# Reordering the aggregation, gate products and state update across engines, with separate semaphores for new and moved node states

A Trainium2 kernel in raw Bass, reviewed for correctness before it was run.

## The reference

~~~python
import numpy as np
import jax
import jax.numpy as jnp
def _softmax(x, axis=-1):
    return jax.nn.softmax(x, axis=axis)
def _gelu(x):
    return jax.nn.gelu(x, approximate=True)
def _silu(x):
    return jax.nn.silu(x)
def _sigmoid(x):
    return jax.nn.sigmoid(x)
def _layernorm(x, axis=-1, eps=1e-05):
    m = jnp.mean(x, axis=axis, keepdims=True)
    v = jnp.var(x, axis=axis, keepdims=True)
    return (x - m) / jnp.sqrt(v + eps)
def _scatter_add(tgt, idx, src, axis=0):
    return tgt.at[idx].add(src)
def _segment_sum(src, seg, n):
    return jax.ops.segment_sum(src, seg, n)
kernel_name = 'mk_adj_preln_d1_adj_r2_3c8eb3'
def setup_inputs(seed: int=0):
    np.random.seed(seed)
    _w = jnp.asarray
    def _rec_inputs():
        import jax
        import jax.numpy as jnp
        _gk = jax.random.key(seed)
        x = 7.22e-05 + 1 * jax.random.normal(jax.random.fold_in(_gk, 1), (32, 256, 256), jnp.float32)
        _a = jax.random.bernoulli(jax.random.fold_in(_gk, 2), 0.015625, (256, 256))
        _a = jnp.logical_or(_a, jnp.swapaxes(_a, -1, -2))
        _a = jnp.logical_or(_a, jnp.eye(256, dtype=bool))
        _af = _a.astype(jnp.float32)
        _af = _af * jax.random.uniform(jax.random.fold_in(_gk, 3), (256, 256), jnp.float32, 0.05, 0.00390622)
        adj = _af
        return (x, adj)
    x, adj = _rec_inputs()
    def _L0_gnn_setup():
        import jax, jax.numpy as jnp
        import numpy as np
        B, N, D, T = (64, 128, 256, 3)
        def _lin(v, W, b):
            return jnp.einsum('...i,oi->...o', v, W) + b
        key = jax.random.key(seed)
        ks = jax.random.split(key, 12)
        s2 = 1.0 / np.sqrt(2 * D)
        s1 = 1.0 / np.sqrt(D)
        return {'x': jax.random.normal(ks[0], (B, N, D), jnp.float32), 'in_mat': jax.random.uniform(ks[1], (N, N), jnp.float32) / N, 'out_mat': jax.random.uniform(ks[2], (N, N), jnp.float32) / N, 'w3_w': jax.random.normal(ks[3], (D, 2 * D), jnp.float32) * s2, 'w3_b': jnp.zeros((D,), jnp.float32), 'u3_w': jax.random.normal(ks[4], (D, D), jnp.float32) * s1, 'u3_b': jnp.zeros((D,), jnp.float32), 'w4_w': jax.random.normal(ks[5], (D, 2 * D), jnp.float32) * s2, 'w4_b': jnp.zeros((D,), jnp.float32), 'w5_w': jax.random.normal(ks[6], (D, 2 * D), jnp.float32) * s2, 'w5_b': jnp.zeros((D,), jnp.float32), 'u5_w': jax.random.normal(ks[7], (D, D), jnp.float32) * s1, 'u5_b': jnp.zeros((D,), jnp.float32)}
    _L0_gnn_all = _L0_gnn_setup()
    _L0_gnn_in = {k: v for k, v in _L0_gnn_all.items() if k in ('w3_w', 'w3_b', 'u3_w', 'u3_b', 'w4_w', 'w4_b', 'w5_w', 'w5_b', 'u5_w', 'u5_b')}
    del _L0_gnn_all
    return {'x': x, 'adj': adj, 'L0_gnn_w3_w': _L0_gnn_in['w3_w'], 'L0_gnn_w3_b': _L0_gnn_in['w3_b'], 'L0_gnn_u3_w': _L0_gnn_in['u3_w'], 'L0_gnn_u3_b': _L0_gnn_in['u3_b'], 'L0_gnn_w4_w': _L0_gnn_in['w4_w'], 'L0_gnn_w4_b': _L0_gnn_in['w4_b'], 'L0_gnn_w5_w': _L0_gnn_in['w5_w'], 'L0_gnn_w5_b': _L0_gnn_in['w5_b'], 'L0_gnn_u5_w': _L0_gnn_in['u5_w'], 'L0_gnn_u5_b': _L0_gnn_in['u5_b']}
def reference(x, adj, L0_gnn_w3_w, L0_gnn_w3_b, L0_gnn_u3_w, L0_gnn_u3_b, L0_gnn_w4_w, L0_gnn_w4_b, L0_gnn_w5_w, L0_gnn_w5_b, L0_gnn_u5_w, L0_gnn_u5_b):
    import jax
    import jax.numpy as jnp
    def _L0_gnn_ref(x, in_mat, out_mat, w3_w, w3_b, u3_w, u3_b, w4_w, w4_b, w5_w, w5_b, u5_w, u5_b):
        import jax, jax.numpy as jnp
        import numpy as np
        B, N, D, T = (64, 128, 256, 3)
        def _lin(v, W, b):
            return jnp.einsum('...i,oi->...o', v, W) + b
        h = x
        for _ in range(T):
            a_in = jnp.einsum('nm,bmd->bnd', in_mat, h)
            a_out = jnp.einsum('nm,bmd->bnd', out_mat, h)
            av = jnp.concatenate([a_in, a_out], axis=-1)
            z = jax.nn.sigmoid(_lin(av, w3_w, w3_b) + _lin(h, u3_w, u3_b))
            r = jax.nn.sigmoid(_lin(av, w4_w, w4_b) + _lin(h, u3_w, u3_b))
            hv = jnp.tanh(_lin(av, w5_w, w5_b) + _lin(r * h, u5_w, u5_b))
            h = (1.0 - z) * h + z * hv
        return h
    h = jnp.maximum(_layernorm(x, axis=-1), 0.0)
    x = x + _L0_gnn_ref(h, adj, adj, L0_gnn_w3_w, L0_gnn_w3_b, L0_gnn_u3_w, L0_gnn_u3_b, L0_gnn_w4_w, L0_gnn_w4_b, L0_gnn_w5_w, L0_gnn_w5_b, L0_gnn_u5_w, L0_gnn_u5_b)
    return x
_drawn_inputs = setup_inputs
def setup_inputs(seed=0):
    import zlib
    import numpy as np
    out = dict(_drawn_inputs(seed))
    spreads = {'L0_gnn_w3_b': (0.0, 0.586),
     'L0_gnn_u3_b': (0.0, 0.511),
     'L0_gnn_w4_b': (0.0, 0.8),
     'L0_gnn_w5_b': (0.0, 0.1),
     'L0_gnn_u5_b': (0.0, 0.1)}
    factors = {'L0_gnn_w4_w': 6.146}
    for name, (base, spread) in spreads.items():
        noise = np.random.default_rng([zlib.crc32(name.encode()), seed]).standard_normal(out[name].shape)
        drawn = base * np.exp(spread * noise) if base else spread * noise
        out[name] = jnp.asarray(drawn.astype(out[name].dtype))
    for name, factor in factors.items():
        out[name] = (out[name] * factor).astype(out[name].dtype)
    return out
~~~

## The kernel before

This version passed the check below.

~~~python
from contextlib import ExitStack
import concourse.bass as bass
from concourse import mybir
F32 = mybir.dt.float32
F32R = mybir.dt.float32r
ALU = mybir.AluOpType
ACT = mybir.ActivationFunctionType
P = 128
EPS = 1e-5
ADJ, U3, W4, W5, W34, U5 = range(6)
def gnn_kernel(nc, x, adj, w3_w, w3_b, u3_w, u3_b, w4_w, w4_b, w5_w, w5_b, u5_w, u5_b, out):
    NBATCH, N, D = x.shape
    STEPS = 3
    GB = 512 // N
    ROWS = GB * N
    KC = D // P
    NCH = N // P
    RB = GB * NCH
    GROUPS = NBATCH // GB
    PAIRS = GROUPS // 2
    SEGS = 2 * STEPS
    LAST = PAIRS * SEGS - 1
    BK = 32
    BP = P // BK
    assert D == 256 and N == 256 and GROUPS % 2 == 0
    x_rows = x.rearrange("(g b) (p c) d -> g p b (c d)", b=GB, c=NCH)
    out_rows = out.rearrange("(g b) (p c) d -> g p b (c d)", b=GB, c=NCH)
    with ExitStack() as ctx:
        def sb(name, shape, dt=F32):
            return ctx.enter_context(nc.sbuf_tensor(name, shape, dt))
        def psum(name, shape):
            return ctx.enter_context(nc.psum_tensor(name, shape, F32))
        def sem(name):
            return ctx.enter_context(nc.semaphore(name))
        ident = sb("ident", [P, P])
        neg_half = sb("neg_half", [P, RB])
        warm = sb("warm", [P, 1])
        w_nat = {k: sb(f"{k}_nat", [P, KC, 2 * D]) for k in ("w3", "w4", "w5")}
        u_nat = {k: sb(f"{k}_nat", [P, KC, D]) for k in ("u3", "u5")}
        adj_nat = sb("adj_nat", [P, NCH, N])
        w_sum = {k: sb(f"{k}_sum", [P, KC, D]) for k in ("w3", "w4", "w5")}
        w_diff = sb("w_diff", [P, KC, D])
        mat_hi = sb("mat_hi", [P, 6, KC, D], F32R)
        mat_lo = sb("mat_lo", [P, 6, KC, D], F32R)
        bias_rows = sb("bias_rows", [5 * KC, P])
        bias_cols = sb("bias_cols", [P, 5 * KC])
        bias_z = sb("bias_z", [P, KC])
        bias_r = sb("bias_r", [P, KC])
        bias_h = sb("bias_h", [P, KC])
        x_in = [sb(f"x_in{q}", [P, RB, D]) for q in range(2)]
        x_keep = [sb(f"x_keep{q}", [P, RB, D]) for q in range(2)]
        normed = [sb(f"normed{q}", [P, RB, D]) for q in range(2)]
        nat_hi = [sb(f"nat_hi{q}", [P, RB, D], F32R) for q in range(2)]
        nat_lo = [sb(f"nat_lo{q}", [P, RB, D], F32R) for q in range(2)]
        hT = [sb(f"hT{q}", [P, KC, ROWS]) for q in range(2)]
        hT_hi = [sb(f"hT_hi{q}", [P, KC, ROWS], F32R) for q in range(2)]
        hT_lo = [sb(f"hT_lo{q}", [P, KC, ROWS], F32R) for q in range(2)]
        y_out = [sb(f"y_out{q}", [P, RB, D]) for q in range(2)]
        a_hi = sb("a_hi", [P, KC, ROWS], F32R)
        a_lo = sb("a_lo", [P, KC, ROWS], F32R)
        r = sb("r", [P, KC, ROWS])
        rh = sb("rh", [P, KC, ROWS])
        rh_hi = sb("rh_hi", [P, KC, ROWS], F32R)
        rh_lo = sb("rh_lo", [P, KC, ROWS], F32R)
        z = sb("z", [P, KC, ROWS])
        hv = sb("hv", [P, KC, ROWS])
        delta = sb("delta", [P, KC, ROWS])
        blocks = sb("blocks", [P, BP, KC, RB, BK])
        moved = sb("moved", [P, BP, KC, RB, BK])
        bounce = nc.dram_tensor("bounce", [P, BP, KC * RB * BK], F32, kind="Internal").ap()
        stats = sb("stats", [P, RB, 6])
        mean2 = sb("mean2", [P, RB])
        mdiff = sb("mdiff", [P, RB])
        msq = sb("msq", [P, RB])
        m2sum = sb("m2sum", [P, RB])
        mean = sb("mean", [P, RB])
        var = sb("var", [P, RB])
        rstd = sb("rstd", [P, RB])
        ps_a = psum("ps_a", [P, KC, ROWS])
        ps_r = psum("ps_r", [P, KC, ROWS])
        ps_h = psum("ps_h", [P, KC, ROWS])
        ps_t = psum("ps_t", [P, 2, ROWS])
        loaded = {k: sem(f"{k}_loaded") for k in ("adj", "u3", "w4", "w5", "w3", "u5")}
        b_loaded = sem("b_loaded")
        x_loaded = [sem("x_loaded_a"), sem("x_loaded_b")]
        y_free = [sem("y_free_a"), sem("y_free_b")]
        ident_zero = sem("ident_zero")
        ident_ready = sem("ident_ready")
        w_summed = sem("w_summed")
        mat_turned = sem("mat_turned")
        mat_hi_ready = sem("mat_hi_ready")
        mat_ready = sem("mat_ready")
        bias_turned = sem("bias_turned")
        bias_copied = sem("bias_copied")
        bias_ready = sem("bias_ready")
        tables_in = sem("tables_in")
        agg_done = sem("agg_done")
        r_pre_done = sem("r_pre_done")
        z_pre_done = sem("z_pre_done")
        hv_pre_done = sem("hv_pre_done")
        a_hi_ready = sem("a_hi_ready")
        a_split = sem("a_split")
        r_ready = sem("r_ready")
        z_ready = sem("z_ready")
        hv_ready = sem("hv_ready")
        rh_ready = sem("rh_ready")
        rh_hi_ready = sem("rh_hi_ready")
        rh_split = sem("rh_split")
        delta_ready = sem("delta_ready")
        zdelta_ready = sem("zdelta_ready")
        hT_new = sem("hT_new")
        hT_hi_ready = sem("hT_hi_ready")
        hT_split = sem("hT_split")
        nat_hi_ready = sem("nat_hi_ready")
        nat_split = sem("nat_split")
        blocks_ready = sem("blocks_ready")
        bounced = sem("bounced")
        moved_in = sem("moved_in")
        turned = sem("turned")
        turn_taken = sem("turn_taken")
        stat_step = sem("stat_step")
        rstd_ready = sem("rstd_ready")
        normed_ready = sem("normed_ready")
        y_ready = sem("y_ready")
        x_kept = [sem("x_kept_a"), sem("x_kept_b")]
        def seg(pair, j):
            return pair * SEGS + j
        def new_group(pair, j):
            return 2 * pair + (1 if j == 0 else 2)
        STAT_STEPS = 6
        def triple(pe, dst, st_hi, st_lo, mv_hi, mv_lo, first, last):
            pe.matmul(dst, st_hi, mv_hi, start=first, stop=False, skip_group_check=True)
            pe.matmul(dst, st_hi, mv_lo, start=False, stop=False, skip_group_check=True)
            return pe.matmul(dst, st_lo, mv_hi, start=False, stop=last, skip_group_check=True)
        def product(pe, dst, mat, o, mv_hi, mv_lo, k, first, last):
            cols = slice(o * P, (o + 1) * P)
            return triple(pe, dst[:, o, :], mat_hi[:, mat, k, cols], mat_lo[:, mat, k, cols],
                          mv_hi[:, k, :], mv_lo[:, k, :], first, last)
        def mat_bank(i):
            return (ps_r, ps_h, ps_t)[i // 2][:, i % 2, :].rearrange("p (k o) -> p k o", k=KC)
        def moved_chunk(k):
            return moved[:, :, k].rearrange("p q b f -> p b q f")
        def chunk(t, k):
            return t[:, :, k * P:(k + 1) * P].rearrange("p b (q f) -> p b q f", f=BK)
        def bits(t):
            return t.bitcast(F32)
        block = ctx.enter_context(nc.Block())
        @block.sync
        def _(sp):
            def batches(t):
                return t[:].rearrange("p (b c) d -> p b (c d)", b=GB)
            for q in range(2):
                sp.sem_inc(y_free[q], 16)
            sp.dma_start(batches(x_in[0]), x_rows[0]).then_inc(x_loaded[0], 16)
            sp.dma_start(adj_nat[:], adj.rearrange("(p c) m -> p c m", c=NCH)).then_inc(loaded["adj"], 16)
            for k, w, t in (("u3", u3_w, u_nat["u3"]), ("w4", w4_w, w_nat["w4"]), ("w5", w5_w, w_nat["w5"]),
                            ("w3", w3_w, w_nat["w3"]), ("u5", u5_w, u_nat["u5"])):
                sp.dma_start(t[:], w.rearrange("(c p) d -> p c d", p=P)).then_inc(loaded[k], 16)
            sp.dma_start(batches(x_in[1]), x_rows[1]).then_inc(x_loaded[1], 16)
            def load_next(pair, q):
                sp.wait_ge(x_kept[q], pair + 1)
                sp.dma_start(batches(x_in[q]), x_rows[2 * (pair + 1) + q]).then_inc(x_loaded[q], 16)
            def store(pair, q):
                sp.wait_ge(y_ready, 2 * pair + q + 1)
                sp.dma_start(out_rows[2 * pair + q], batches(y_out[q])).then_inc(y_free[q], 16)
            def move_blocks(s):
                for k in range(KC):
                    sp.wait_ge(blocks_ready, 2 * s + k + 1)
                    sp.dma_start(bounce[:, :, k * RB * BK:(k + 1) * RB * BK],
                                 blocks[:, :, k].rearrange("p w b f -> p w (b f)")).then_inc(bounced, 16)
                sp.wait_ge(bounced, 16 * KC * (s + 1))
                for w in range(BP):
                    sp.dma_start(moved[w * BK:(w + 1) * BK].rearrange("i q k b f -> i q (k b f)"),
                                 bounce.rearrange("(q i) w e -> w i q e", i=BK)[w]).then_inc(moved_in, 16)
            def segment(pair, j, more=True):
                s, q = seg(pair, j), j % 2
                move_blocks(s - 1)
                if j in (2, 3) and more:
                    load_next(pair, q)
                if j == SEGS - 1:
                    store(pair, 0)
                if j == 0:
                    store(pair - 1, 1)
            with sp.Fori(0, PAIRS - 1) as pair:
                for j in range(1, SEGS):
                    segment(pair, j)
                segment(pair + 1, 0)
            for j in range(1, SEGS):
                segment(PAIRS - 1, j, more=False)
            for b in range(GB):
                sp.wait_ge(y_ready, GROUPS + b)
                sp.dma_start(out_rows[GROUPS - 1][:, b], batches(y_out[1])[:, b]).then_inc(y_free[1], 16)
            sp.wait_ge(y_free[0], 16 * (PAIRS + 1))
            sp.wait_ge(y_free[1], 16 * (PAIRS + GB))
        @block.gpsimd
        def _(pool):
            nc.gpsimd.memset(ident[:], 0.0).then_inc(ident_zero, 1)
            pool.wait_ge(ident_zero, 1)
            nc.gpsimd.affine_select(out=ident[:], in_=ident[:], compare_op=ALU.not_equal, fill=1.0, base=0,
                                    pattern=[[-1, P]], channel_multiplier=1).then_inc(ident_ready, 1)
            nc.gpsimd.memset(neg_half[:], -0.5).then_inc(ident_ready, 1)
            pool.wait_ge(ident_ready, 2)
            with pool.Fori(0, GROUPS) as group:
                pool.wait_ge(stat_step, group * STAT_STEPS + STAT_STEPS)
                nc.gpsimd.tensor_tensor(rstd[:], var[:], neg_half[:], ALU.pow).then_inc(rstd_ready, 1)
        @block.tensor
        def _(pe):
            def turn_matrix(i, rows):
                for k in range(KC):
                    for o in range(KC):
                        t = pe.transpose(mat_bank(i)[:, k, o * P:(o + 1) * P], rows(o, k), ident[:])
                t.then_inc(mat_turned, 1)
            def turn_new(group, q):
                pe.wait_ge(normed_ready, group + 1)
                for k in range(KC):
                    for b in range(RB):
                        t = pe.transpose(ps_t[:, k, b * P:(b + 1) * P], normed[q][:, b, k * P:(k + 1) * P], ident[:])
                    t.then_inc(turned, 1)
            def turn_last():
                pe.wait_ge(turn_taken, 2 * GROUPS)
                pe.wait_ge(hT_new, 2 * LAST + 2)
                for b in range(RB):
                    for k in range(KC):
                        at = (b % 2) * D + k * P
                        t = pe.transpose(ps_t[:, b // 2, at:at + P], hT[1][:, k, b * P:(b + 1) * P], ident[:])
                    if b % 2 == 1:
                        t.then_inc(turned, 1)
            def segment(pair, j, tail=True, new=False):
                s, q = seg(pair, j), j % 2
                start = not tail
                if tail:
                    pe.wait_ge(a_split, 2 * s)
                else:
                    pe.wait_ge(mat_ready, ADJ + 1)
                    pe.wait_ge(bias_copied, 1)
                for c in range(KC):
                    pe.wait_ge(nat_split, 2 * s + c + 1)
                    cols = slice(c * P, (c + 1) * P)
                    for b in range(GB):
                        for m in range(NCH):
                            mm = triple(pe, ps_a[:, c, b * N:(b + 1) * N],
                                        nat_hi[q][:, b * NCH + m, cols], nat_lo[q][:, b * NCH + m, cols],
                                        mat_hi[:, ADJ, m, :], mat_lo[:, ADJ, m, :], m == 0, m == NCH - 1)
                    mm.then_inc(agg_done, 1)
                if start:
                    pe.wait_ge(w_summed, 2)
                    turn_matrix(W5, lambda o, k: w_sum["w5"][:, o, k * P:(k + 1) * P])
                    pe.wait_ge(mat_ready, U3 + 1)
                pe.wait_ge(hT_split, 2 * s + 2)
                if tail:
                    pe.wait_ge(z_ready, 2 * s)
                for o in range(KC):
                    for k in range(KC):
                        product(pe, ps_r, U3, o, hT_hi[q], hT_lo[q], k, k == 0, False)
                if start:
                    pe.wait_ge(mat_ready, W4 + 1)
                for o in range(KC):
                    for k in range(KC):
                        if o == 0:
                            pe.wait_ge(a_split, 2 * s + k + 1)
                        mm = product(pe, ps_r, W4, o, a_hi, a_lo, k, False, k == KC - 1)
                    mm.then_inc(r_pre_done, 1)
                if tail:
                    pe.wait_ge(hv_ready, 2 * s)
                else:
                    pe.wait_ge(turn_taken, 2)
                    pe.wait_ge(w_summed, 4)
                    turn_matrix(W34, lambda o, k: w_diff[:, o, k * P:(k + 1) * P])
                    pe.wait_ge(loaded["u5"], 16)
                    turn_matrix(U5, lambda o, k: u_nat["u5"][:, o, k * P:(k + 1) * P])
                    pe.wait_ge(mat_ready, W5 + 1)
                for o in range(KC):
                    for k in range(KC):
                        product(pe, ps_h, W5, o, a_hi, a_lo, k, k == 0, False)
                if start:
                    pe.wait_ge(mat_ready, W34 + 1)
                for o in range(KC):
                    pe.wait_ge(r_ready, 2 * s + o + 1)
                    for k in range(KC):
                        mm = product(pe, ps_r, W34, o, a_hi, a_lo, k, False, k == KC - 1)
                    mm.then_inc(z_pre_done, 1)
                if start:
                    pe.wait_ge(mat_ready, U5 + 1)
                if new:
                    group = new_group(pair, j)
                    pe.wait_ge(turn_taken, 2 * group)
                    turn_new(group, 1 - q)
                for o in range(KC):
                    for k in range(KC):
                        if o == 0:
                            pe.wait_ge(rh_split, 2 * s + k + 1)
                        mm = product(pe, ps_h, U5, o, rh_hi, rh_lo, k, False, k == KC - 1)
                    mm.then_inc(hv_pre_done, 1)
            pe.wait_ge(ident_ready, 1)
            pe.wait_ge(b_loaded, 5 * 16)
            pe.transpose(ps_a[:, 0, 0:5 * KC], bias_rows[:], ident[0:5 * KC, 0:5 * KC]).then_inc(bias_turned, 1)
            pe.wait_ge(loaded["adj"], 16)
            turn_matrix(ADJ, lambda o, k: adj_nat[:, o, k:N:NCH])
            pe.wait_ge(loaded["u3"], 16)
            turn_matrix(U3, lambda o, k: u_nat["u3"][:, o, k * P:(k + 1) * P])
            turn_new(0, 0)
            pe.wait_ge(w_summed, 1)
            turn_matrix(W4, lambda o, k: w_sum["w4"][:, o, k * P:(k + 1) * P])
            segment(0, 0, tail=False, new=True)
            with pe.Fori(0, PAIRS - 1) as pair:
                for j in range(1, SEGS):
                    segment(pair, j, new=j == SEGS - 1)
                segment(pair + 1, 0, new=True)
            for j in range(1, SEGS):
                segment(PAIRS - 1, j)
            turn_last()
        @block.scalar
        def _(act):
            def split_new(group, q):
                act.wait_ge(normed_ready, group + 1)
                nc.scalar.activation(nat_hi[q][:], normed[q][:], ACT.Relu).then_inc(nat_hi_ready, 2)
            def take_new(q, group):
                for k in range(KC):
                    act.wait_ge(turned, 2 * group + k + 1)
                    nc.scalar.activation(hT_hi[q][:, k, :], ps_t[:, k, :], ACT.Relu).then_inc(hT_hi_ready, 1)
                    nc.scalar.activation(hT[q][:, k, :], ps_t[:, k, :], ACT.Relu).then_inc(turn_taken, 1)
            def split_matrix(i):
                act.wait_ge(mat_turned, i + 1)
                nc.scalar.activation(mat_hi[:, i], mat_bank(i), ACT.Copy).then_inc(mat_hi_ready, 1)
            def keep_x(pair, q, s):
                act.wait_ge(zdelta_ready, 2 * (s - 1))
                act.wait_ge(normed_ready, 2 * pair + q + 1)
                act.wait_ge(x_loaded[q], 16 * (pair + 1))
                nc.scalar.activation(x_keep[q][:], x_in[q][:], ACT.Copy).then_inc(x_kept[q], 1)
            def segment(pair, j, tail=True, new=False, more=True):
                s, q = seg(pair, j), j % 2
                last_step = j in (0, SEGS - 1)
                if j in (2, 3):
                    keep_x(pair, q, s)
                for c in range(KC):
                    act.wait_ge(agg_done, 2 * s + c + 1)
                    nc.scalar.activation(a_hi[:, c, :], ps_a[:, c, :], ACT.Copy).then_inc(a_hi_ready, 1)
                if not tail:
                    split_matrix(W5)
                if tail and not last_step:
                    act.wait_ge(hT_new, 2 * s)
                    nc.scalar.activation(hT_hi[1 - q][:], hT[1 - q][:], ACT.Copy).then_inc(hT_hi_ready, 2)
                if tail:
                    act.wait_ge(rh_ready, 2 * s)
                for o in range(KC):
                    act.wait_ge(r_pre_done, 2 * s + o + 1)
                    nc.scalar.activation(r[:, o, :], ps_r[:, o, :], ACT.Sigmoid,
                                         bias=bias_r[:, o:o + 1]).then_inc(r_ready, 1)
                if not tail:
                    split_matrix(W34)
                    split_matrix(U5)
                for c in range(KC):
                    act.wait_ge(rh_ready, 2 * s + c + 1)
                    nc.scalar.activation(rh_hi[:, c, :], rh[:, c, :], ACT.Copy).then_inc(rh_hi_ready, 1)
                if tail and not last_step:
                    act.wait_ge(moved_in, 16 * BP * s)
                    for k in range(KC):
                        nc.scalar.activation(chunk(nat_hi[1 - q], k), moved_chunk(k),
                                             ACT.Copy).then_inc(nat_hi_ready, 1)
                if not tail:
                    split_new(1, 1)
                if j >= SEGS - 2 and more:
                    split_new(2 * (pair + 1) + q, q)
                if tail:
                    act.wait_ge(zdelta_ready, 2 * s)
                for o in range(KC):
                    act.wait_ge(z_pre_done, 2 * s + o + 1)
                    nc.scalar.activation(z[:, o, :], ps_r[:, o, :], ACT.Sigmoid,
                                         bias=bias_z[:, o:o + 1]).then_inc(z_ready, 1)
                if new:
                    if tail:
                        act.wait_ge(blocks_ready, 2 * s)
                    take_new(1 - q, new_group(pair, j))
                for o in range(KC):
                    act.wait_ge(hv_pre_done, 2 * s + o + 1)
                    nc.scalar.activation(hv[:, o, :], ps_h[:, o, :], ACT.Tanh,
                                         bias=bias_h[:, o:o + 1]).then_inc(hv_ready, 1)
            for i, b in enumerate((w3_b, u3_b, w4_b, w5_b, u5_b)):
                act.dma_start(bias_rows[i * KC:(i + 1) * KC, :], b.rearrange("(c p) -> c p", p=P)).then_inc(b_loaded, 16)
            act.wait_ge(ident_ready, 2)
            nc.scalar.activation(warm[:], neg_half[:, 0:1], ACT.Sigmoid).then_inc(tables_in, 1)
            split_matrix(ADJ)
            split_matrix(U3)
            split_new(0, 0)
            take_new(0, 0)
            split_matrix(W4)
            act.wait_ge(bias_ready, 3)
            segment(0, 0, tail=False, new=True)
            with act.Fori(0, PAIRS - 1) as pair:
                for j in range(1, SEGS):
                    segment(pair, j, new=j == SEGS - 1)
                segment(pair + 1, 0, new=True)
            for j in range(1, SEGS):
                segment(PAIRS - 1, j, more=False)
        @block.vector
        def _(dve):
            def measure(group, pair, q):
                step = lambda n: group * STAT_STEPS + n
                dve.wait_ge(x_loaded[q], 16 * (pair + 1))
                for b in range(RB):
                    last = nc.vector.bn_stats(stats[:, b, :], x_in[q][:, b, :])
                last.then_inc(stat_step, 1)
                dve.wait_ge(stat_step, step(1))
                nc.vector.tensor_tensor(mean2[:], stats[:, :, 1], stats[:, :, 4], ALU.add)
                nc.vector.tensor_tensor(mdiff[:], stats[:, :, 1], stats[:, :, 4], ALU.subtract)
                nc.vector.tensor_tensor(m2sum[:], stats[:, :, 2], stats[:, :, 5], ALU.add).then_inc(stat_step, 1)
                dve.wait_ge(stat_step, step(2))
                nc.vector.tensor_tensor(msq[:], mdiff[:], mdiff[:], ALU.mult).then_inc(stat_step, 1)
                nc.vector.tensor_scalar(mean[:], mean2[:], 0.5, None, ALU.mult).then_inc(stat_step, 1)
                dve.wait_ge(stat_step, step(4))
                nc.vector.tensor_scalar(msq[:], msq[:], 0.25, EPS, ALU.mult, ALU.add).then_inc(stat_step, 1)
                dve.wait_ge(stat_step, step(5))
                nc.vector.scalar_tensor_tensor(out=var[:], in0=m2sum[:], scalar=1.0 / D, in1=msq[:],
                                               op0=ALU.mult, op1=ALU.add).then_inc(stat_step, 1)
            def normalise(group, q):
                dve.wait_ge(rstd_ready, group + 1)
                for b in range(RB):
                    last = nc.vector.tensor_scalar(normed[q][:, b, :], x_in[q][:, b, :], mean[:, b:b + 1],
                                                   rstd[:, b:b + 1], ALU.subtract, ALU.mult)
                last.then_inc(normed_ready, 1)
            def split_new(group, q, s):
                dve.wait_ge(normed_ready, group + 1)
                dve.wait_ge(nat_hi_ready, 2 * s + 2)
                nc.vector.scalar_tensor_tensor(out=nat_lo[q][:], in0=normed[q][:], scalar=0.0, in1=bits(nat_hi[q][:]),
                                               op0=ALU.max, op1=ALU.subtract).then_inc(nat_split, 2)
            def split_matrix(i):
                dve.wait_ge(mat_hi_ready, i + 1)
                nc.vector.tensor_tensor(mat_lo[:, i], mat_bank(i), bits(mat_hi[:, i]),
                                        ALU.subtract).then_inc(mat_ready, 1)
            def take_new(q, s, group):
                for k in range(KC):
                    dve.wait_ge(hT_hi_ready, 2 * s + k + 1)
                    dve.wait_ge(turn_taken, 2 * group + k + 1)
                    nc.vector.tensor_tensor(hT_lo[q][:, k, :], hT[q][:, k, :], bits(hT_hi[q][:, k, :]),
                                            ALU.subtract).then_inc(hT_split, 1)
            def make_delta(s, q, c):
                dve.wait_ge(hv_ready, 2 * s + c + 1)
                nc.vector.tensor_tensor(delta[:, c, :], hv[:, c, :], hT[q][:, c, :],
                                        ALU.subtract).then_inc(delta_ready, 1)
            def make_zdelta(s, c):
                dve.wait_ge(delta_ready, 2 * s + c + 1)
                nc.vector.tensor_tensor(delta[:, c, :], z[:, c, :], delta[:, c, :],
                                        ALU.mult).then_inc(zdelta_ready, 1)
            def make_state(s, q, c):
                dve.wait_ge(zdelta_ready, 2 * s + c + 1)
                nc.vector.tensor_tensor(hT[q][:, c, :], hT[q][:, c, :], delta[:, c, :],
                                        ALU.add).then_inc(hT_new, 1)
            def split_a(s, c):
                dve.wait_ge(a_hi_ready, 2 * s + c + 1)
                nc.vector.tensor_tensor(a_lo[:, c, :], ps_a[:, c, :], bits(a_hi[:, c, :]),
                                        ALU.subtract).then_inc(a_split, 1)
            def split_state(s, q):
                dve.wait_ge(hT_hi_ready, 2 * s + 2)
                nc.vector.tensor_tensor(hT_lo[q][:], hT[q][:], bits(hT_hi[q][:]), ALU.subtract).then_inc(hT_split, 2)
            def make_blocks(s, q, k):
                dve.wait_ge(hT_new, 2 * s + k + 1)
                nc.vector.transpose(blocks[:, :, k].rearrange("p w b f -> p b w f"),
                                    hT[q][:, k, :].rearrange("p (b w i) -> p b w i", b=RB,
                                                             i=BK)).then_inc(blocks_ready, 1)
            def take_state(s, q):
                dve.wait_ge(moved_in, 16 * BP * (s - 1))
                for k in range(KC):
                    dve.wait_ge(nat_hi_ready, 2 * s + k + 1)
                    nc.vector.tensor_tensor(chunk(nat_lo[q], k), moved_chunk(k), chunk(bits(nat_hi[q][:]), k),
                                            ALU.subtract).then_inc(nat_split, 1)
            def add_x(pair, q, s):
                dve.wait_ge(y_free[q], 16 * (pair + 1))
                dve.wait_ge(moved_in, 16 * BP * (s + 1))
                for k in range(KC):
                    last = nc.vector.tensor_tensor(chunk(y_out[q], k), moved_chunk(k), chunk(x_keep[q], k), ALU.add)
                last.then_inc(y_ready, 1)
            def add_x_last():
                dve.wait_ge(y_free[1], 16 * PAIRS)
                for b in range(GB):
                    dve.wait_ge(turned, 2 * GROUPS + b + 1)
                    nc.vector.tensor_tensor(y_out[1][:, NCH * b:NCH * (b + 1), :],
                                            ps_t[:, b, :].rearrange("p (c d) -> p c d", d=D),
                                            x_keep[1][:, NCH * b:NCH * (b + 1), :], ALU.add).then_inc(y_ready, 1)
            def segment(pair, j, tail=True, new=False, more=True):
                s, q = seg(pair, j), j % 2
                last_step = j in (0, SEGS - 1)
                if tail:
                    make_delta(s - 1, 1 - q, 0)
                    make_zdelta(s - 1, 0)
                    make_state(s - 1, 1 - q, 0)
                    split_a(s, 0)
                    make_delta(s - 1, 1 - q, 1)
                    make_blocks(s - 1, 1 - q, 0)
                    split_a(s, 1)
                    make_zdelta(s - 1, 1)
                    make_state(s - 1, 1 - q, 1)
                    make_blocks(s - 1, 1 - q, 1)
                else:
                    for c in range(KC):
                        split_a(s, c)
                    split_matrix(W5)
                    measure(1, 0, 1)
                    normalise(1, 1)
                if tail and not last_step:
                    split_state(s + 1, 1 - q)
                for c in range(KC):
                    dve.wait_ge(r_ready, 2 * s + c + 1)
                    nc.vector.tensor_tensor(rh[:, c, :], r[:, c, :], hT[q][:, c, :], ALU.mult).then_inc(rh_ready, 1)
                if not tail:
                    split_matrix(W34)
                    split_matrix(U5)
                for c in range(KC):
                    dve.wait_ge(rh_hi_ready, 2 * s + c + 1)
                    nc.vector.tensor_tensor(rh_lo[:, c, :], rh[:, c, :], bits(rh_hi[:, c, :]),
                                            ALU.subtract).then_inc(rh_split, 1)
                if not tail:
                    split_new(1, 1, 1)
                if j in (3, 4) and more:
                    measure(2 * (pair + 1) + 1 - q, pair + 1, 1 - q)
                    normalise(2 * (pair + 1) + 1 - q, 1 - q)
                if tail and not last_step:
                    take_state(s + 1, 1 - q)
                elif tail:
                    add_x(pair if j else pair - 1, 1 - q, s - 1)
                if j >= SEGS - 2 and more:
                    split_new(2 * (pair + 1) + q, q, seg(pair + 1, q))
                if new:
                    take_new(1 - q, s + 1, new_group(pair, j))
            def sum_halves(k):
                dve.wait_ge(loaded[k], 16)
                nc.vector.tensor_tensor(w_sum[k][:], w_nat[k][:, :, 0:D], w_nat[k][:, :, D:2 * D],
                                        ALU.add).then_inc(w_summed, 1)
            measure(0, 0, 0)
            dve.wait_ge(bias_turned, 1)
            nc.vector.tensor_copy(bias_cols[:], ps_a[:, 0, 0:5 * KC]).then_inc(bias_copied, 1)
            dve.wait_ge(bias_copied, 1)
            b_w3, b_u3, b_w4, b_w5, b_u5 = (bias_cols[:, i * KC:(i + 1) * KC] for i in range(5))
            nc.vector.tensor_tensor(bias_z[:], b_w3, b_u3, ALU.add).then_inc(bias_ready, 1)
            nc.vector.tensor_tensor(bias_r[:], b_w4, b_u3, ALU.add).then_inc(bias_ready, 1)
            nc.vector.tensor_tensor(bias_h[:], b_w5, b_u5, ALU.add).then_inc(bias_ready, 1)
            normalise(0, 0)
            split_matrix(ADJ)
            split_matrix(U3)
            sum_halves("w4")
            split_new(0, 0, 0)
            sum_halves("w5")
            take_new(0, 0, 0)
            sum_halves("w3")
            split_matrix(W4)
            dve.wait_ge(w_summed, 3)
            nc.vector.tensor_tensor(w_diff[:], w_sum["w3"][:], w_sum["w4"][:], ALU.subtract).then_inc(w_summed, 1)
            segment(0, 0, tail=False, new=True)
            with dve.Fori(0, PAIRS - 1) as pair:
                for j in range(1, SEGS):
                    segment(pair, j, new=j == SEGS - 1)
                segment(pair + 1, 0, new=True)
            for j in range(1, SEGS):
                segment(PAIRS - 1, j, more=False)
            for c in range(KC):
                make_delta(LAST, 1, c)
                make_zdelta(LAST, c)
                make_state(LAST, 1, c)
            add_x_last()
_INS = ["x", "adj", "L0_gnn_w3_w", "L0_gnn_w3_b", "L0_gnn_u3_w", "L0_gnn_u3_b", "L0_gnn_w4_w", "L0_gnn_w4_b",
        "L0_gnn_w5_w", "L0_gnn_w5_b", "L0_gnn_u5_w", "L0_gnn_u5_b"]
def kernel(**inputs):
    import numpy as _np
    import concourse.bacc as _bacc
    from concourse import mybir as _mybir
    from concourse.bass_utils import run_bass_kernel_spmd as _run
    nc = _bacc.Bacc("TRN2", target_bir_lowering=False, num_devices=1)
    arrays, args = {}, []
    for name in _INS:
        a = _np.ascontiguousarray(inputs[name])
        arrays[f"in_{name}"] = a
        args.append(nc.dram_tensor(f"in_{name}", a.shape, _mybir.dt.from_np(a.dtype), kind="ExternalInput").ap())
    x = inputs["x"]
    args.append(nc.dram_tensor("out_x", x.shape, _mybir.dt.from_np(_np.dtype("float32")), kind="ExternalOutput").ap())
    gnn_kernel(nc, *args)
    r = _run(nc, [arrays], core_ids=[0])
    return r.results[0]["out_x"]
~~~

## The change

The change shortens the dependency chain between consecutive segments. PE starts the U3 gate products as soon as each `ps_r` bank has been read, and runs the adjacency aggregation inside that block. VectorE finishes the previous group's state update before it splits the aggregate. Node-layout states of fresh groups get their own counters, `new_nat_hi_ready` and `new_nat_split`, so that their split can move ahead of the split of moved states.

~~~diff
--- before.py
+++ after.py
@@ -110,22 +110,26 @@
         zdelta_ready = sem("zdelta_ready")
         hT_new = sem("hT_new")
         hT_hi_ready = sem("hT_hi_ready")
         hT_split = sem("hT_split")
+        blocks_ready = sem("blocks_ready")
         nat_hi_ready = sem("nat_hi_ready")
         nat_split = sem("nat_split")
-        blocks_ready = sem("blocks_ready")
         bounced = sem("bounced")
         moved_in = sem("moved_in")
         turned = sem("turned")
         turn_taken = sem("turn_taken")
         stat_step = sem("stat_step")
         rstd_ready = sem("rstd_ready")
         normed_ready = sem("normed_ready")
+        new_nat_hi_ready = sem("new_nat_hi_ready")
+        new_nat_split = sem("new_nat_split")
         y_ready = sem("y_ready")
         x_kept = [sem("x_kept_a"), sem("x_kept_b")]
         def seg(pair, j):
             return pair * SEGS + j
+        def moved_before(pair, j):
+            return pair * (SEGS - 2) + j - 2
         def new_group(pair, j):
             return 2 * pair + (1 if j == 0 else 2)
         STAT_STEPS = 6
         def triple(pe, dst, st_hi, st_lo, mv_hi, mv_lo, first, last):
@@ -224,43 +228,51 @@
                         at = (b % 2) * D + k * P
                         t = pe.transpose(ps_t[:, b // 2, at:at + P], hT[1][:, k, b * P:(b + 1) * P], ident[:])
                     if b % 2 == 1:
                         t.then_inc(turned, 1)
-            def segment(pair, j, tail=True, new=False):
+            def aggregate(pair, j, start):
                 s, q = seg(pair, j), j % 2
-                start = not tail
-                if tail:
-                    pe.wait_ge(a_split, 2 * s)
-                else:
+                if start:
                     pe.wait_ge(mat_ready, ADJ + 1)
                     pe.wait_ge(bias_copied, 1)
+                else:
+                    pe.wait_ge(a_split, 2 * s)
+                if j < 2:
+                    pe.wait_ge(new_nat_split, 2 * pair + q + 1)
                 for c in range(KC):
-                    pe.wait_ge(nat_split, 2 * s + c + 1)
+                    if j >= 2:
+                        pe.wait_ge(nat_split, 2 * moved_before(pair, j) + c + 1)
                     cols = slice(c * P, (c + 1) * P)
                     for b in range(GB):
                         for m in range(NCH):
                             mm = triple(pe, ps_a[:, c, b * N:(b + 1) * N],
                                         nat_hi[q][:, b * NCH + m, cols], nat_lo[q][:, b * NCH + m, cols],
                                         mat_hi[:, ADJ, m, :], mat_lo[:, ADJ, m, :], m == 0, m == NCH - 1)
                     mm.then_inc(agg_done, 1)
+            def segment(pair, j, tail=True, new=False):
+                s, q = seg(pair, j), j % 2
+                start = not tail
                 if start:
+                    aggregate(pair, j, start)
                     pe.wait_ge(w_summed, 2)
                     turn_matrix(W5, lambda o, k: w_sum["w5"][:, o, k * P:(k + 1) * P])
                     pe.wait_ge(mat_ready, U3 + 1)
                 pe.wait_ge(hT_split, 2 * s + 2)
-                if tail:
-                    pe.wait_ge(z_ready, 2 * s)
-                for o in range(KC):
+                for o in range(KC):
+                    if tail:
+                        pe.wait_ge(z_ready, 2 * (s - 1) + o + 1)
                     for k in range(KC):
+                        if tail and (o, k) == (1,1):
+                            aggregate(pair, j, start)
                         product(pe, ps_r, U3, o, hT_hi[q], hT_lo[q], k, k == 0, False)
                 if start:
                     pe.wait_ge(mat_ready, W4 + 1)
-                for o in range(KC):
-                    for k in range(KC):
-                        if o == 0:
-                            pe.wait_ge(a_split, 2 * s + k + 1)
+                for k in range(KC):
+                    pe.wait_ge(a_split, 2 * s + k + 1)
+                    for o in range(KC):
                         mm = product(pe, ps_r, W4, o, a_hi, a_lo, k, False, k == KC - 1)
-                    mm.then_inc(r_pre_done, 1)
+                        if k == KC - 1:
+                            mm.then_inc(r_pre_done, 1)
                 if tail:
                     pe.wait_ge(hv_ready, 2 * s)
                 else:
                     pe.wait_ge(turn_taken, 2)
@@ -312,9 +324,9 @@
         @block.scalar
         def _(act):
             def split_new(group, q):
                 act.wait_ge(normed_ready, group + 1)
-                nc.scalar.activation(nat_hi[q][:], normed[q][:], ACT.Relu).then_inc(nat_hi_ready, 2)
+                nc.scalar.activation(nat_hi[q][:], normed[q][:], ACT.Relu).then_inc(new_nat_hi_ready, 1)
             def take_new(q, group):
                 for k in range(KC):
                     act.wait_ge(turned, 2 * group + k + 1)
                     nc.scalar.activation(hT_hi[q][:, k, :], ps_t[:, k, :], ACT.Relu).then_inc(hT_hi_ready, 1)
@@ -351,17 +363,17 @@
                     split_matrix(U5)
                 for c in range(KC):
                     act.wait_ge(rh_ready, 2 * s + c + 1)
                     nc.scalar.activation(rh_hi[:, c, :], rh[:, c, :], ACT.Copy).then_inc(rh_hi_ready, 1)
+                if j >= SEGS - 2 and more:
+                    split_new(2 * (pair + 1) + q, q)
                 if tail and not last_step:
                     act.wait_ge(moved_in, 16 * BP * s)
                     for k in range(KC):
                         nc.scalar.activation(chunk(nat_hi[1 - q], k), moved_chunk(k),
                                              ACT.Copy).then_inc(nat_hi_ready, 1)
                 if not tail:
                     split_new(1, 1)
-                if j >= SEGS - 2 and more:
-                    split_new(2 * (pair + 1) + q, q)
                 if tail:
                     act.wait_ge(zdelta_ready, 2 * s)
                 for o in range(KC):
                     act.wait_ge(z_pre_done, 2 * s + o + 1)
@@ -417,13 +429,13 @@
                 for b in range(RB):
                     last = nc.vector.tensor_scalar(normed[q][:, b, :], x_in[q][:, b, :], mean[:, b:b + 1],
                                                    rstd[:, b:b + 1], ALU.subtract, ALU.mult)
                 last.then_inc(normed_ready, 1)
-            def split_new(group, q, s):
+            def split_new(group, q):
                 dve.wait_ge(normed_ready, group + 1)
-                dve.wait_ge(nat_hi_ready, 2 * s + 2)
+                dve.wait_ge(new_nat_hi_ready, group + 1)
                 nc.vector.scalar_tensor_tensor(out=nat_lo[q][:], in0=normed[q][:], scalar=0.0, in1=bits(nat_hi[q][:]),
-                                               op0=ALU.max, op1=ALU.subtract).then_inc(nat_split, 2)
+                                               op0=ALU.max, op1=ALU.subtract).then_inc(new_nat_split, 1)
             def split_matrix(i):
                 dve.wait_ge(mat_hi_ready, i + 1)
                 nc.vector.tensor_tensor(mat_lo[:, i], mat_bank(i), bits(mat_hi[:, i]),
                                         ALU.subtract).then_inc(mat_ready, 1)
@@ -456,12 +468,12 @@
                 dve.wait_ge(hT_new, 2 * s + k + 1)
                 nc.vector.transpose(blocks[:, :, k].rearrange("p w b f -> p b w f"),
                                     hT[q][:, k, :].rearrange("p (b w i) -> p b w i", b=RB,
                                                              i=BK)).then_inc(blocks_ready, 1)
-            def take_state(s, q):
-                dve.wait_ge(moved_in, 16 * BP * (s - 1))
-                for k in range(KC):
-                    dve.wait_ge(nat_hi_ready, 2 * s + k + 1)
+            def take_state(s, q, n):
+                dve.wait_ge(moved_in, 16 * BP * (s + 1))
+                for k in range(KC):
+                    dve.wait_ge(nat_hi_ready, 2 * n + k + 1)
                     nc.vector.tensor_tensor(chunk(nat_lo[q], k), moved_chunk(k), chunk(bits(nat_hi[q][:]), k),
                                             ALU.subtract).then_inc(nat_split, 1)
             def add_x(pair, q, s):
                 dve.wait_ge(y_free[q], 16 * (pair + 1))
@@ -481,16 +493,16 @@
                 last_step = j in (0, SEGS - 1)
                 if tail:
                     make_delta(s - 1, 1 - q, 0)
                     make_zdelta(s - 1, 0)
+                    make_delta(s - 1, 1 - q, 1)
                     make_state(s - 1, 1 - q, 0)
-                    split_a(s, 0)
-                    make_delta(s - 1, 1 - q, 1)
+                    make_zdelta(s - 1, 1)
                     make_blocks(s - 1, 1 - q, 0)
-                    split_a(s, 1)
-                    make_zdelta(s - 1, 1)
                     make_state(s - 1, 1 - q, 1)
                     make_blocks(s - 1, 1 - q, 1)
+                    split_a(s, 0)
+                    split_a(s, 1)
                 else:
                     for c in range(KC):
                         split_a(s, c)
                     split_matrix(W5)
@@ -508,18 +520,19 @@
                     dve.wait_ge(rh_hi_ready, 2 * s + c + 1)
                     nc.vector.tensor_tensor(rh_lo[:, c, :], rh[:, c, :], bits(rh_hi[:, c, :]),
                                             ALU.subtract).then_inc(rh_split, 1)
                 if not tail:
-                    split_new(1, 1, 1)
+                    split_new(1, 1)
                 if j in (3, 4) and more:
                     measure(2 * (pair + 1) + 1 - q, pair + 1, 1 - q)
+                if j >= SEGS - 2 and more:
+                    split_new(2 * (pair + 1) + q, q)
+                if j in (3, 4) and more:
                     normalise(2 * (pair + 1) + 1 - q, 1 - q)
                 if tail and not last_step:
-                    take_state(s + 1, 1 - q)
+                    take_state(s - 1, 1 - q, moved_before(pair, j + 1))
                 elif tail:
                     add_x(pair if j else pair - 1, 1 - q, s - 1)
-                if j >= SEGS - 2 and more:
-                    split_new(2 * (pair + 1) + q, q, seg(pair + 1, q))
                 if new:
                     take_new(1 - q, s + 1, new_group(pair, j))
             def sum_halves(k):
                 dve.wait_ge(loaded[k], 16)
@@ -536,9 +549,9 @@
             normalise(0, 0)
             split_matrix(ADJ)
             split_matrix(U3)
             sum_halves("w4")
-            split_new(0, 0, 0)
+            split_new(0, 0)
             sum_halves("w5")
             take_new(0, 0, 0)
             sum_halves("w3")
             split_matrix(W4)
~~~

## The check

The check is the build for the chip, then a run in the instruction-level simulator with its race detector on. The run must end, and the outputs must be finite and agree with the reference within bounds. The ways it can end:

A. it passes
B. a data race: two accesses to the same memory (SBUF, PSUM or DRAM) that nothing orders, a PSUM bank conflict among them
C. a semaphore race: a wait that different increments can meet, or an increment or clear that is not ordered with a wait and can change what the wait sees
D. deadlock or hang: instructions wait on each other for ever, whether the build finds the cycle, the simulator stops, or the run times out
E. NaN or inf turns up in an output or on the way
F. wrong values: finite, but they differ from the reference by more than the check allows
G. a read of memory that was never written or still holds another tile's data, or an access out of bounds
H. the build refuses the kernel: no space, an operand or instruction that the hardware rules do not allow, or a check of the builder such as low-precision accumulation
I. the chip stops the program with an error

## The review, before the run

Sizes: 16 groups, 8 pairs, 6 segments per pair, s = 6·pair + j. Each of `ps_a`, `ps_r`, `ps_h` and `ps_t` covers two whole banks, one per `o` or `c`.

**Split counters (the place that deserves the least trust).**
- ACT increments `nat_hi_ready` and DVE increments `nat_split` only at j = 1..4, by two per segment. Segment (pair, j) prepares segment j+1.
- `moved_before(pair, j + 1)` is 4·pair + j − 1, exactly the number of moved states before it. PE at j ≥ 2 waits for `2 * moved_before(pair, j) + c + 1`. The last wait is 2·31 + 2 = 64, and 8·4·2 = 64 increments exist.
- New groups increment by one in group order: 0, 1, then j = 4 and j = 5 of seven pairs, 16 in all. PE waits for `2 * pair + q + 1`, at most 16.
- Each counter has one incrementing engine. ACT and DVE both do `split_new` before the moved state at j = 4, so neither waits on the other in reverse.
- `take_state(s - 1, ...)` waits for `16 * BP * (s + 1)` of its argument, which is 16·BP·s of the segment. This is the old value and matches ACT.

**`ps_r`.** U3 into bank o now waits for `z_ready >= 2 * (s - 1) + o + 1`, so ACT has finished z from that bank. PE may write bank 0 while ACT reads bank 1; W34 against r already did this. The PSUM page of the Trainium skill confines a start flag's clearing to one bank. The aggregation, placed between the U3 products for (1,0) and (1,1), therefore leaves the open sum in `ps_r` bank 1 intact.

**W4 with k outside.** Each bank still gets k = 0 then k = 1 without start. `r_pre_done` rises after o = 0 and then o = 1, both at k = 1. `a_split` is awaited before each k.

**`ps_a`, `a_hi`, `a_lo`.** Aggregation waits for `a_split >= 2 * s`, so both readers of the previous aggregate are done. ACT overwrites `a_hi` after `agg_done`, which follows the previous W34 in PE order.

**`nat_hi`, `nat_lo`.** At j = 4 and 5, `split_new` overwrites slot q, which this segment's aggregation read. ACT has already waited for both `agg_done` values, and DVE for both `a_hi_ready` values. Moved states go to slot 1−q, last read one segment earlier.

**`hT_hi`, `hT_lo`.** The U3 product left after the aggregation reads slot q, while ACT and DVE rewrite slot 1−q. Slot q is rewritten only in s+1, after that segment's `agg_done` or `turned`.

**DVE tail.** `make_zdelta`, `make_state` and `make_blocks` each keep a wait on their producer: `delta_ready`, `zdelta_ready`, `hT_new`. The interleaved work is on the other column chunk. ACT rewrites z and hv after `zdelta_ready >= 2 * s`, which still follows both deltas.

**`blocks`, `moved`, `bounce`.** The previous segment's `take_state` or `add_x` waited for `moved_in`, so the bounce is finished before `make_blocks` writes. `moved` is refilled only after `blocks_ready`, which follows the DVE reads, and those follow ACT's reads through `nat_hi_ready`.

**Statistics.** `split_new` between `measure` and `normalise` touches neither `mean` nor `rstd`. Its `normed_ready` was met at j = 3 or 4.

**Cycles.** PE in s needs `hT_split`, `z_ready`, `nat_split` or `new_nat_split`, and `a_split >= 2 * s`, all produced in s−1. ACT's `a_hi` then needs only PE. DVE's state update needs hv of s−1, and `split_a` follows it. ACT's wait on `hT_new` comes after its `a_hi` writes, and DVE raises `hT_new` before it needs them. Nothing closes a loop.

**Start and end.** Segment (0,0) aggregates first, with `mat_ready`, `bias_copied` and `new_nat_split >= 1`. The mid-U3 call is guarded by `tail`. `more=False` drops only new groups.

**Numerics.** Each bank sums the same terms in the same order as before.

A 92%, B 3%, C 1%, D 2%, E 0.3%, F 1%, G 0.2%, H 0.4%, I 0.1%.
Forecast: A

## The result

The version passed the check.

## An earlier try

An earlier version of this change failed with a data race:

~~~text
RaceCondition: Single-core race (core 0)
READ(nat_lo1) without proper synchronization with prior op WRITE(nat_lo1) which is DVE instruction #154, but this READ is only synchronized with DVE instructions through #149.
Prior Instruction I-2487 : DVE TensorTensor wait:S[nat_hi_ready]>=R[DVE_tmp_2484] out=[dt.float32r@nat_lo1_set:[[1024, 128], [256, 4], [1, 128]]] in=[dt.float32@moved_set:[[1024, 128], [32, 4], [256, 4], [1, 32]], dt.float32@nat_hi1_set:[[1024, 128], [256, 4], [1, 128]]] op=AluOpType.subtract  update:S[nat_split]++1
Current Instruction I-910 :  PE Matmult out=[dt.float32@ps_a_set:[[1024, 128], [1, 256]]] in=[dt.float32r@mat_hi_set:[[3072, 128], [1, 256]], dt.float32r@nat_lo1_set:[[1024, 128], [1, 128]]] start_tensor_calc=False stop_tensor_calc=False tile_size=(128, 128) tile_position=(0, 0) 
~~~

From that version to this one:

~~~diff
--- before.py
+++ after.py
@@ -111,9 +111,9 @@
         hT_new = sem("hT_new")
         hT_hi_ready = sem("hT_hi_ready")
         hT_split = sem("hT_split")
+        blocks_ready = sem("blocks_ready")
         nat_hi_ready = sem("nat_hi_ready")
         nat_split = sem("nat_split")
-        blocks_ready = sem("blocks_ready")
         bounced = sem("bounced")
         moved_in = sem("moved_in")
         turned = sem("turned")
@@ -121,10 +121,14 @@
         stat_step = sem("stat_step")
         rstd_ready = sem("rstd_ready")
         normed_ready = sem("normed_ready")
+        new_nat_hi_ready = sem("new_nat_hi_ready")
+        new_nat_split = sem("new_nat_split")
         y_ready = sem("y_ready")
         x_kept = [sem("x_kept_a"), sem("x_kept_b")]
         def seg(pair, j):
             return pair * SEGS + j
+        def moved_before(pair, j):
+            return pair * (SEGS - 2) + j - 2
         def new_group(pair, j):
             return 2 * pair + (1 if j == 0 else 2)
         STAT_STEPS = 6
@@ -225,14 +229,18 @@
                         t = pe.transpose(ps_t[:, b // 2, at:at + P], hT[1][:, k, b * P:(b + 1) * P], ident[:])
                     if b % 2 == 1:
                         t.then_inc(turned, 1)
-            def aggregate(s, q, start):
+            def aggregate(pair, j, start):
+                s, q = seg(pair, j), j % 2
                 if start:
                     pe.wait_ge(mat_ready, ADJ + 1)
                     pe.wait_ge(bias_copied, 1)
                 else:
                     pe.wait_ge(a_split, 2 * s)
+                if j < 2:
+                    pe.wait_ge(new_nat_split, 2 * pair + q + 1)
                 for c in range(KC):
-                    pe.wait_ge(nat_split, 2 * s + c + 1)
+                    if j >= 2:
+                        pe.wait_ge(nat_split, 2 * moved_before(pair, j) + c + 1)
                     cols = slice(c * P, (c + 1) * P)
                     for b in range(GB):
                         for m in range(NCH):
@@ -244,7 +252,7 @@
                 s, q = seg(pair, j), j % 2
                 start = not tail
                 if start:
-                    aggregate(s, q, start)
+                    aggregate(pair, j, start)
                     pe.wait_ge(w_summed, 2)
                     turn_matrix(W5, lambda o, k: w_sum["w5"][:, o, k * P:(k + 1) * P])
                     pe.wait_ge(mat_ready, U3 + 1)
@@ -254,7 +262,7 @@
                         pe.wait_ge(z_ready, 2 * (s - 1) + o + 1)
                     for k in range(KC):
                         if tail and (o, k) == (1,1):
-                            aggregate(s, q, start)
+                            aggregate(pair, j, start)
                         product(pe, ps_r, U3, o, hT_hi[q], hT_lo[q], k, k == 0, False)
                 if start:
                     pe.wait_ge(mat_ready, W4 + 1)
@@ -317,7 +325,7 @@
         def _(act):
             def split_new(group, q):
                 act.wait_ge(normed_ready, group + 1)
-                nc.scalar.activation(nat_hi[q][:], normed[q][:], ACT.Relu).then_inc(nat_hi_ready, 2)
+                nc.scalar.activation(nat_hi[q][:], normed[q][:], ACT.Relu).then_inc(new_nat_hi_ready, 1)
             def take_new(q, group):
                 for k in range(KC):
                     act.wait_ge(turned, 2 * group + k + 1)
@@ -422,11 +430,11 @@
                     last = nc.vector.tensor_scalar(normed[q][:, b, :], x_in[q][:, b, :], mean[:, b:b + 1],
                                                    rstd[:, b:b + 1], ALU.subtract, ALU.mult)
                 last.then_inc(normed_ready, 1)
-            def split_new(group, q, s):
+            def split_new(group, q):
                 dve.wait_ge(normed_ready, group + 1)
-                dve.wait_ge(nat_hi_ready, 2 * s + 2)
+                dve.wait_ge(new_nat_hi_ready, group + 1)
                 nc.vector.scalar_tensor_tensor(out=nat_lo[q][:], in0=normed[q][:], scalar=0.0, in1=bits(nat_hi[q][:]),
-                                               op0=ALU.max, op1=ALU.subtract).then_inc(nat_split, 2)
+                                               op0=ALU.max, op1=ALU.subtract).then_inc(new_nat_split, 1)
             def split_matrix(i):
                 dve.wait_ge(mat_hi_ready, i + 1)
                 nc.vector.tensor_tensor(mat_lo[:, i], mat_bank(i), bits(mat_hi[:, i]),
@@ -461,10 +469,10 @@
                 nc.vector.transpose(blocks[:, :, k].rearrange("p w b f -> p b w f"),
                                     hT[q][:, k, :].rearrange("p (b w i) -> p b w i", b=RB,
                                                              i=BK)).then_inc(blocks_ready, 1)
-            def take_state(s, q):
-                dve.wait_ge(moved_in, 16 * BP * (s - 1))
-                for k in range(KC):
-                    dve.wait_ge(nat_hi_ready, 2 * s + k + 1)
+            def take_state(s, q, n):
+                dve.wait_ge(moved_in, 16 * BP * (s + 1))
+                for k in range(KC):
+                    dve.wait_ge(nat_hi_ready, 2 * n + k + 1)
                     nc.vector.tensor_tensor(chunk(nat_lo[q], k), moved_chunk(k), chunk(bits(nat_hi[q][:]), k),
                                             ALU.subtract).then_inc(nat_split, 1)
             def add_x(pair, q, s):
@@ -513,15 +521,15 @@
                     nc.vector.tensor_tensor(rh_lo[:, c, :], rh[:, c, :], bits(rh_hi[:, c, :]),
                                             ALU.subtract).then_inc(rh_split, 1)
                 if not tail:
-                    split_new(1, 1, 1)
+                    split_new(1, 1)
                 if j in (3, 4) and more:
                     measure(2 * (pair + 1) + 1 - q, pair + 1, 1 - q)
                 if j >= SEGS - 2 and more:
-                    split_new(2 * (pair + 1) + q, q, seg(pair + 1, q))
+                    split_new(2 * (pair + 1) + q, q)
                 if j in (3, 4) and more:
                     normalise(2 * (pair + 1) + 1 - q, 1 - q)
                 if tail and not last_step:
-                    take_state(s + 1, 1 - q)
+                    take_state(s - 1, 1 - q, moved_before(pair, j + 1))
                 elif tail:
                     add_x(pair if j else pair - 1, 1 - q, s - 1)
                 if new:
@@ -542,7 +550,7 @@
             split_matrix(ADJ)
             split_matrix(U3)
             sum_halves("w4")
-            split_new(0, 0, 0)
+            split_new(0, 0)
             sum_halves("w5")
             take_new(0, 0, 0)
             sum_halves("w3")
~~~

## Which parts matter

Each of these was run through the same check:

- the change without its part at lines 250 to 262 (from `if tail:`) of the kernel before: deadlocked ("DeadlockException: Deadlock detected! / simulate(): machine quiescent with 43 timeline(s) still parked — deadlock: /   core 0 I-1388: parked on SemWait { wait: SyncWait { sync_type: semaphore, id: 121, ant_name: Some("agg_done"), wait_mode: sem_ge_reg, wait_value: None, wait_reg: Some("Activation_tmp_1385") }, receive_overhead_ns: 8 }")

## Why

**The split counters decide.** The version under review has ACT and DVE do `split_new` for the next pair before the moved state in segment j = 4. That is safe here because fresh and moved states no longer share a counter and the wait values were recounted. `split_new` raises `new_nat_hi_ready` and `new_nat_split`. Only `take_state` raises `nat_split`.

The earlier try had the same DVE order with one shared `nat_split`, and it raced. In pair 0:

- The two `split_new` calls of the start leave `nat_split` at 4, and the moved states made in j = 1, 2 and 3 raise it to 10.
- In j = 4 `split_new` for segment 6 ran first and raised it to 12.
- PE in segment 5 waited for `2 * s + c + 1`, which is 11 and 12. Both were met by the wrong group's increments.
- `take_state`, which fills `nat_lo[1]` for segment 5, comes after that `split_new`, so neither wait covered it.

The report fits this. Counting one number per DVE compute instruction from 1, the preamble ends at 29, segment 0 at 56, and j = 1, 2, 3 at 73, 90 and 122. In j = 4, fifteen instructions reach 137 and `measure` reaches 148. `split_new` is then #149, the four `tensor_scalar` of `normalise` are 150 to 153, and the first `take_state` write is #154. The report says PE was synchronised "through #149" and names #154 as the unordered write of `nat_lo1`.

Now PE waits for `2 * moved_before(pair, j) + c + 1` when j ≥ 2. For pair 0, j = 5 that is 7 and 8. Six increments exist before j = 4 and only `take_state` adds the next two. Fresh groups wait for `2 * pair + q + 1`, in group order.

`take_state` now receives s − 1 and waits for `16 * BP * (s + 1)` of it. That is 16·BP·s of the segment, as before. Passing s − 1 while keeping the old `(s - 1)` expression would have set the `moved_in` wait two segments, 2·BP transfers, too low. DVE would then have rested on `nat_hi_ready`, which ACT raises after its own `moved_in` wait (not run).

**The aggregation call inside U3.** With lines 250 to 262 put back, the run deadlocked on `agg_done`. In that code a tail segment on PE goes through `hT_split`, `z_ready` and U3 to the W4 wait on `a_split`, with no call to `aggregate`. Only the start segment calls it, so `agg_done` stops at 2.

ACT's first wait in segment 1 is `act.wait_ge(agg_done, 2 * s + c + 1)`, which is 3. DVE's `split_a` waits for ACT's `a_hi`, and PE waits for `split_a`. No instruction that could raise `agg_done` above 2 comes before PE's wait, so ACT, DVE and PE stay parked. This run shows that the call is needed. It says nothing about the `z_ready` and W4 edits restored with it.

**`ps_r` reuse.** `pe.wait_ge(z_ready, 2 * (s - 1) + o + 1)` lets U3 write bank o only after ACT has read z from that bank. Waiting once, for o = 0 only, would let PE write bank 1 while ACT may still read it (not run).

**Open sums and W4 order.** The aggregation falls between two U3 products, but its start flags act on `ps_a`, in other banks. `if k == KC - 1` keeps `r_pre_done` behind the last product of each bank. An increment at k = 0 would release the sigmoid on a partial sum (not run).

**DVE tail.** `make_zdelta`, `make_state` and `make_blocks` keep the wait on their producer.

The evidence does not test the `z_ready`, W4 and DVE tail edits one by one. They rest on the passing run and on the code.

## On a chip

The pass leaves open how the new overlap behaves in time on a chip, where PE may write one bank of `ps_r` while ScalarE reads the other. The PSUM page of the Trainium skill reports such pairs on different banks as clean on trn2, but no run of this kernel on a chip is shown, and neither is any gain in speed.

## The review in hindsight

The forecast was right, and the deciding step was the count of the split counters. The review called them "the place that deserves the least trust", and the earlier try failed exactly there. It wrote that ACT and DVE increment `nat_split` and `nat_hi_ready` "only at j = 1..4, by two per segment" and matched this to `moved_before`, up to the last wait of 64 against 64 increments. It then counted the fresh groups separately to 16. With separate counters no wait can be met by the other kind of state, which is what the shared counter allowed, and the two counts show that the new wait values match the increments.

Its check that `16 * BP * (s + 1)` of the new argument equals the old value closed the other easy slip in the same function. The remark that the mid-U3 call is "guarded by `tail`", with segment (0,0) aggregating first, covers the place where the run with a part left out stopped. One detail under Cycles is loose: `new_nat_split` for a later pair is raised two segments before its wait (at j = 4 for j = 0, at j = 5 for j = 1), not in s−1. The conclusion there does not change.

## What to carry to other kernels

When a change swaps the order of two producers that raise one semaphore, recount which producer's increments meet each wait; a total that still adds up can release a reader on the wrong data. Giving each producer its own counter removes this, but every wait value must then be recounted over all trips, including segments that no longer contribute. When work moves into a helper, check that every path that used to do it still calls the helper, because a counter that nobody raises parks its waiters for ever.
